# A change to a kernel

A Trainium2 kernel in raw Bass. Each change is traced through the code before it is run; then its result is given, and at the end why.

## The inputs

From the reference program:

~~~python
kernel_name = 'mk_xattn_ffn_d1_seqx_r8_b68cb5'
~~~

The reference program's inputs, by name, type and shape:

~~~text
x: float32 [8, 256, 128]
ctx_1024: float32 [8, 256, 128]
L0_xattn_W_Q: float32 [128, 128]
L0_xattn_W_K: float32 [128, 128]
L0_xattn_W_V: float32 [128, 128]
L0_xattn_W_O: float32 [128, 128]
L0_ffn_Wr: float32 [128, 8]
L0_ffn_br: float32 [8]
L0_ffn_W1: float32 [8, 128, 256]
L0_ffn_b1: float32 [8, 256]
L0_ffn_W2: float32 [8, 256, 128]
L0_ffn_b2: float32 [8, 128]
~~~

## The kernel

This version passes the check below. Parts that the changes do not touch are left out, as marked.

~~~python
from contextlib import ExitStack
import concourse.bass as bass
from concourse import mybir
F32 = mybir.dt.float32
F32R = mybir.dt.float32r
BF16 = mybir.dt.bfloat16
U32 = mybir.dt.uint32
I32 = mybir.dt.int32
ALU = mybir.AluOpType
ACT = mybir.ActivationFunctionType
AX = mybir.AxisListType
# ... lines 12 to 20 stand in the diff
    H, DH = 8, D // 8
    E = br.shape[0]
    HID = 2 * D
    TT = S // P
    NT = B * TT
    HC = HID // P
    PAIRS = H // 2
    UNITS = TT * TT
    HQ = H * P
    BANK = 512
# ... lines 31 to 35 left out
    group_of = {b: g for g, members in enumerate(GROUPS) for b in members}
    region = [len(members) * S for members in GROUPS]
    tiles = [2 * len(members) * TT + E - 1 for members in GROUPS]
    first_tile = [sum(tiles[:g]) for g in range(len(GROUPS))]
    MAXT = -(-max(tiles) // 4) * 4
    BUFS, Y_BUFS, H_BUFS = 6, 6, 3
    with ExitStack() as stack:
        def sb(name, shape, dt=F32):
            return stack.enter_context(nc.sbuf_tensor(name, shape, dt))
        def ps(name, shape, dt=F32):
            return stack.enter_context(nc.psum_tensor(name, shape, dt))
        def sem(name):
            return stack.enter_context(nc.semaphore(name))
        ident = sb("ident", [P, P])
        neg_ident = sb("neg_ident", [P, P], F32R)
# ... lines 51 to 56 stand in the diff
        e_row = [sb(f"e_row{g}", [P, E]) for g in range(len(GROUPS))]
        neg_half = sb("neg_half", [P, 2 * B])
        fill = sb("fill", [P, ROW])
        w_qkvo = sb("w_qkvo", [P, 4, D])
# ... lines 61 to 68 left out
        ln1_neg = sb("ln1_neg", [P, NT])
        ln1_off = sb("ln1_off", [P, NT])
        minus_one = sb("minus_one", [P, NT])
        xn = sb("xn", [P, 3, TT, D])
        xnT = sb("xnT", [P, S])
        q_parts = sb("q_parts", [P, 2, S], F32R)
# ... lines 75 to 81 stand in the diff
        e_sb = sb("e_sb", [P, UNITS, HQ])
        half_sum = sb("half_sum", [P, HQ // 2])
# ... lines 84 to 87 left out
        attn = sb("attn", [P, 2, TT, H, S])
        headsT = sb("headsT", [P, S])
        x1 = sb("x1", [P, NT, D])
        ln2_stats = sb("ln2_stats", [P, TT, 6])
        ln2_mv = sb("ln2_mv", [P, TT, 2])
        ln2_var = sb("ln2_var", [P, TT])
# ... lines 94 to 107 stand in the diff
        pos_f = sb("pos_f", [P, 2, TT])
        pos = sb("pos", [P, 2, NT], U32)
        xg = [nc.dram_tensor(f"xg{g}", (E * region[g], ROW), F32, kind="Internal").ap() for g in range(len(GROUPS))]
        ytok = nc.dram_tensor("ytok", (2 * B * S, D), F32, kind="Internal").ap()
# ... lines 112 to 146 left out
        post_ps = ps("post_ps", [P, BANK])
# ... lines 148 to 160 left out
        k_done, k_hi_made, k_lo_made = sem("k_done"), sem("k_hi_made"), sem("k_lo_made")
        q_spilled, k_spilled, k_spilled2 = sem("q_spilled"), sem("k_spilled"), sem("k_spilled2")
        k_stack_in, q_stack_in = [sem("k_stack_in0"), sem("k_stack_in1")], [sem("q_stack_in0"), sem("q_stack_in1")]
        v_done, v_taken = sem("v_done"), sem("v_taken")
        scores_done, max_made, shifted, exp_made = (
            sem("scores_done"), sem("max_made"), sem("shifted"), sem("exp_made"))
        sum_step = sem("sum_step")
        sum_made = [sem(f"sum_made{u}") for u in range(UNITS)]
# ... lines 169 to 174 stand in the diff
            sem("ln1_off_step"), sem("ln1_off_made"), sem("ln2_off_made"))
        k_low_done, q_low_done = sem("k_low_done"), sem("q_low_done")
        x1T_done, x1T_taken, logits_done, logits_made = (
            sem("x1T_done"), sem("x1T_taken"), sem("logits_done"), sem("logits_made"))
        router_step, chosen_made, rank_done, slot_made, slot_step, pos_made = (
            sem("router_step"), sem("chosen_made"), sem("rank_done"), sem("slot_made"), sem("slot_step"), sem("pos_made"))
        gap_made, count_made, table_step, where_done, where_made = (
            sem("gap_made"), sem("count_made"), sem("table_step"), sem("where_done"), sem("where_made"))
        table_made, dup_step, skip_made = sem("table_made"), sem("dup_step"), sem("skip_made")
        filled = [sem(f"filled{g}") for g in range(len(GROUPS))]
# ... lines 185 to 187 left out
        xg_done, xgT_taken, h_done, relu_made, y_done, ids_made, y_made = (
# ... lines 189 to 193 left out
        def wait(eng, semaphore, n):
            if n > 0:
                eng.wait_ge(semaphore, n)
        def group_end(b):
            return b == GROUPS[group_of[b]][-1]
# ... lines 199 to 201 left out
        def last_of_group(n):
            g, at = group_at(n)
            return first_tile[g] + tiles[g] - 1
        def steps_before(i):
            return sum(FFN_STEPS.get(j, 0) for j in range(i))
# ... lines 207 to 223 stand in the diff
            return h_ps[:, 0:P] if b < EARLY else e_rcp[:, u, :]
        def hidden(n):
            if roomy(n) and n % 2:
# ... lines 227 to 232 left out
        def y_ps(n):
            if roomy(n) and n % 2:
                return score_ps[:, 0, BANK:BANK + P]
            return xy_ps[:, 0:P]
        SLOTS = UNITS * B
        PERIODS = B + 2
        def pool_sums(n):
# ... lines 240 to 246 stand in the diff
        def _(sp):
            def spill_k(b):
                sp.wait_ge(k_hi_made, b + 1)
                sp.wait_ge(k_lo_made, b + 1)
                for part, spilled in enumerate((k_spilled, k_spilled2)):
                    src = k_parts[:, part, :].bitcast(F32).unsqueeze(1).to_broadcast([P, 2, S])
# ... lines 253 to 311 left out
            def copy_rows(b):
                sp.wait_ge(x1n_made, b + 1)
# ... lines 314 to 320 stand in the diff
                        spill_k(b + 2)
                    if u == 2:
                        load_k_stack(b + 2)
# ... lines 324 to 330 stand in the diff
                for m in range(loads_before(n), loads_before(n + 1)):
                    load_tile(m)
# ... lines 333 to 348 left out
            spill_q(1)
            load_k_stack(1)
# ... lines 351 to 357 stand in the diff
            for b in GROUPS[0]:
                load_y(b)
            for n in range(tiles[0] + 8, sum(tiles)):
                load_tile(n)
            for b in GROUPS[0]:
# ... lines 363 to 370 left out
        def _(pe):
# ... lines 372 to 387 left out
            def transpose_xn(b):
# ... lines 389 to 391 left out
                for t in range(TT):
                    mm = nc.tensor.transpose(kv_ps[:, t * P:(t + 1) * P], xn[:, b % 3, t, :], ident[:])
# ... lines 394 to 397 left out
            def project_v(b):
                pe.wait_ge(q_hi_made, max(b + 1, 2))
                pe.wait_ge(q_lo_made, max(b + 1, 2))
                wait(pe, v_taken, b)
                for t in range(TT):
                    mm = nc.tensor.matmul(kv_ps[:, t * P:(t + 1) * P], ctxT[:, b, t * P:(t + 1) * P],
                                          w_qkvo[:, 2, :], start=True, stop=True)
                mm.then_inc(v_done, 1)
            def scores(b, u):
                n, kt, qt = UNITS * b + u, u // TT, u % TT
# ... lines 408 to 411 left out
                for j in range(PAIRS):
                    mm = nc.tensor.matmul(
# ... lines 414 to 417 left out
            def subtract_max(b, u):
                pe.wait_ge(max_made, UNITS * b + u + 1)
                m4 = shift_m[:, u % 2, :].unsqueeze(1).to_broadcast([P, BANK // P, P])
                for half in range(2):
                    mm = nc.tensor.matmul(score_ps[:, u % 2, half * BANK:(half + 1) * BANK], neg_ident[:], m4,
                                          start=False, stop=True, skip_group_check=True)
                mm.then_inc(shifted, 1)
            def head_sum(b, u):
                if not 0 <= b < B or sum_by(b, u) != "pe":
# ... lines 427 to 432 stand in the diff
                mm.then_inc(sum_made[u], 1)
            def attend_values(b):
                pe.wait_ge(attn_made, UNITS * (b + 1))
                pe.wait_ge(v_taken, b + 1)
                wait(pe, slot_made, b)
                if b and group_end(b - 1):
                    pe.wait_ge(count_made, group_of[b - 1] + 1)
                for odd in range(2):
# ... lines 441 to 447 stand in the diff
            def project_out(b):
                pe.wait_ge(heads_taken, b + 1)
                for t in range(TT):
                    mm = nc.tensor.matmul(post_ps[:, t * P:(t + 1) * P], headsT[:, t * P:(t + 1) * P],
                                          w_qkvo[:, 3, :], start=True, stop=True)
                mm.then_inc(wo_done, 1)
            def transpose_x1(b):
                pe.wait_ge(x1_made, b + 1)
                pe.wait_ge(x1n_made, b + 1)
                for t in range(TT):
                    mm = nc.tensor.transpose(post_ps[:, t * P:(t + 1) * P], xrow[:, TT * b + t, 0, 0:D], ident[:])
                mm.then_inc(x1T_done, 1)
            def route(b):
                if b == 0:
                    pe.wait_ge(small_in, 32)
                pe.wait_ge(x1T_taken, b + 1)
                for t in range(TT):
                    mm = nc.tensor.matmul(post_ps[:, t * E:(t + 1) * E], x1T[:, t * P:(t + 1) * P], wr_sb[:],
                                          start=True, stop=True)
                mm.then_inc(logits_done, 1)
            def rank(b):
                g = group_of[b]
                if b == 0:
                    pe.wait_ge(pool_made, 1)
                pe.wait_ge(chosen_made, b + 1)
                at, head = TT * b, TT * GROUPS[g][0]
                nc.tensor.matmul(post_ps[:, 32:32 + TT * E], before[:], chosen[:, at:at + TT, :].rearrange("p t e -> p (t e)"),
                                 start=True, stop=False, skip_group_check=True)
                for t in range(head, at):
                    nc.tensor.matmul(post_ps[:, 32:32 + TT * E], ones[:], chosen[:, t:t + 1, :].to_broadcast([P, TT, E]),
                                     start=False, stop=False, skip_group_check=True)
                nc.tensor.matmul(post_ps[:, 32 + E:32 + 2 * E], ones[:], chosen[:, at, :], start=False, stop=True,
                                 skip_group_check=True).then_inc(rank_done, 1)
                if group_end(b):
                    pe.wait_ge(slot_made, b + 1)
                    for t in range(head, at + TT):
                        mm = nc.tensor.matmul(post_ps[:, 64:64 + E], ones[:], chosen[:, t, :], start=(t == head),
                                              stop=(t == at + TT - 1), skip_group_check=True)
                    mm.then_inc(rank_done, 1)
# ... lines 487 to 509 left out
            def expert_up(n):
                pe.wait_ge(wb_in[n % BUFS], 16 * (n // BUFS + 1))
                pe.wait_ge(xgT_taken, n + 1)
                pe.wait_ge(attn_made, UNITS * EARLY)
                wait(pe, relu_made, n - 1 if roomy(n) and roomy(n - 1) else n)
                for c in range(HC):
                    mm = nc.tensor.matmul(hidden(n)[:, c * P:(c + 1) * P], wb[:, n % BUFS, c * P:(c + 1) * P],
                                          xgT[:, n % 3, :], start=True, stop=True)
                mm.then_inc(h_done, 1)
# ... lines 519 to 525 stand in the diff
                mm.then_inc(y_done, 1)
            def place_table(g):
# ... lines 528 to 530 left out
                for c in range(3):
                    mm = nc.tensor.matmul(table_ps(g)[:, c * MAXT:(c + 1) * MAXT], where_f[:, c:c + 1].to_broadcast([P, P]),
                                          ident[:, 0:MAXT], start=True, stop=True)
                mm.then_inc(where_done, 1)
            def step(k):
                if tile_at(k, 0) is not None:
                    find_experts(tile_at(k, 0))
                    transpose_tile(tile_at(k, 0))
                if tile_at(k, 1) is not None:
                    expert_up(tile_at(k, 1))
                if tile_at(k, 2) is not None:
                    expert_down(tile_at(k, 2))
            def turn(n):
                b, u = divmod(n, UNITS)
                old, done, coming = b - 2, b - 1, b + 2
                if n == TABLE_TURNS[0]:
                    place_table(0)
                elif n == TABLE_TURNS[1]:
                    place_table(1)
                if u == 1:
                    if coming < B:
# ... lines 552 to 566 stand in the diff
                    if coming < B:
                        transpose_xn(coming)
# ... lines 569 to 590 stand in the diff
            project_k(0)
            transpose_xn(0)
# ... lines 593 to 596 left out
            scores(0, 0)
            scores(0, 1)
# ... lines 599 to 605 stand in the diff
        @block.scalar
        def _(act):
            def take(dst, src, done, b, made):
                act.wait_ge(done, b + 1)
                nc.scalar.activation(dst, src, ACT.Copy).then_inc(made, 1)
            def normalise(dst, src, off, rstd, t):
                return nc.scalar.activation(dst, src, ACT.Identity, bias=off[:, t:t + 1], scale=rstd[:, t:t + 1])
            def make_xn(b):
                act.wait_ge(ln1_off_made, 1 if b == 2 else 2)
                wait(act, xnT_done, b - 2)
                for t in range(TT * b, TT * b + TT):
# ... lines 617 to 622 stand in the diff
                op.then_inc(x1n_made, 1)
            def take_k_lo(b):
                act.wait_ge(k_low_done, b - 1)
                nc.scalar.activation(k_parts[:, 1, :], kv_ps[:, 0:S], ACT.Copy).then_inc(k_lo_made, 1)
            def take_q_lo(b):
                act.wait_ge(q_low_done, b - 1)
                nc.scalar.activation(q_parts[:, 1, :], kv_ps[:, 0:S], ACT.Copy).then_inc(q_lo_made, 1)
            def take_k_hi(b):
                wait(act, k_spilled, 16 * b)
                wait(act, k_spilled2, 16 * b)
                take(k_parts[:, 0, :], kv_ps[:, 0:S], k_done, b, k_hi_made)
            def take_xnT(b):
                wait(act, q_done, b)
                take(xnT[:], kv_ps[:, 0:S], xnT_done, b, xnT_taken)
            def take_q_hi(b):
# ... lines 638 to 647 stand in the diff
                act.wait_ge(shifted, n + 1)
                wait(act, attn_made, n - 3)
                nc.scalar.activation(e_sb[:, u, :], score_ps[:, u % 2, :], ACT.Exp, scale=SCALE).then_inc(exp_made, 1)
            def invert_sum(b, u):
# ... lines 652 to 654 left out
                nc.scalar.activation(log_sum[:, u, :], src, ACT.Ln).then_inc(log_made, 1)
# ... lines 656 to 658 left out
            def take_heads(b):
                wait(act, wo_done, b)
                take(headsT[:], post_ps[:, 0:S], av_done, b, heads_taken)
            def take_x1T(b):
                wait(act, logits_done, b)
                take(x1T[:], post_ps[:, 0:S], x1T_done, b, x1T_taken)
# ... lines 665 to 667 left out
            def relu(n):
                act.wait_ge(h_done, n + 1)
                wait(act, y_done, n - H_BUFS + 1)
# ... lines 671 to 674 left out
            def step(k):
                if tile_at(k, 0) is not None:
                    take_xgT(tile_at(k, 0))
# ... lines 678 to 684 stand in the diff
                b, u = divmod(n, UNITS)
# ... lines 686 to 714 stand in the diff
                    if coming < B:
                        take_q_hi(coming)
# ... lines 717 to 723 stand in the diff
            x_rows = x.rearrange("b (t p) d -> p (b t) d", p=P)
            act.dma_start(x_all[:, TT:2 * TT, :], x_rows[:, TT:2 * TT, :]).then_inc(x1_in, 16)
            act.dma_start(ctxT[:, 1, :], ctx_t[1]).then_inc(ctx_in[1], 16)
            act.dma_start(ctxT[:, 2, :], ctx_t[2]).then_inc(ctx_in[2], 16)
            act.dma_start(x_all[:, 2 * TT:NT, :], x_rows[:, 2 * TT:NT, :]).then_inc(x_in, 16)
            act.dma_start(wr_sb[:], wr).then_inc(small_in, 16)
            act.dma_start(br_sb[:], br.unsqueeze(0).to_broadcast([P, E])).then_inc(small_in, 16)
# ... lines 731 to 734 left out
            take_xnT(1)
            take_q_hi(1)
# ... lines 737 to 743 stand in the diff
            for k in range(tiles[0] + 2, sum(tiles) + 4):
                step(k)
        @block.vector
        def _(dve):
# ... lines 748 to 763 left out
            def add_residual(b):
                dve.wait_ge(wo_done, b + 1)
                nc.vector.tensor_tensor(x1[:, TT * b:TT * b + TT, :].rearrange("p t d -> p (t d)"), post_ps[:, 0:S],
                                        x_all[:, TT * b:TT * b + TT, :].rearrange("p t d -> p (t d)"),
                                        ALU.add).then_inc(x1_made, 1)
            def ln2(b):
                dve.wait_ge(x1_made, b + 1)
                for t in range(TT):
                    op = nc.vector.bn_stats(ln2_stats[:, t, :], x1[:, TT * b + t, :])
                op.then_inc(ln2_step, 1)
                dve.wait_ge(ln2_step, 2 * b + 1)
                for t in range(TT):
# ... lines 776 to 782 stand in the diff
                dve.wait_ge(q_hi_made, b + 1)
                nc.vector.tensor_tensor(q_parts[:, 1, :], kv_ps[:, 0:S], q_parts[:, 0, :].bitcast(F32),
                                        ALU.subtract).then_inc(q_lo_made, 1)
            def k_lo(b):
                wait(dve, k_spilled2, 16 * b)
                dve.wait_ge(k_hi_made, b + 1)
                nc.vector.tensor_tensor(k_parts[:, 1, :], kv_ps[:, 0:S], k_parts[:, 0, :].bitcast(F32),
                                        ALU.subtract).then_inc(k_lo_made, 1)
# ... lines 791 to 794 left out
            def head_sum(b, u):
                if sum_by(b, u) != "dve":
                    return
                dve.wait_ge(exp_made, UNITS * b + u + 1)
                nc.vector.tensor_reduce(e_sum[:, u, :], e_sb[:, u, :].rearrange("p (h q) -> p q h", h=H),
                                        AX.X, ALU.add).then_inc(sum_made[u], 1)
            def normalize(b, u):
                kt, qt = u // TT, u % TT
                dve.wait_ge(rcp_made, UNITS * b + u + 1)
                if u == 0:
                    wait(dve, av_done, b - 1)
                nc.vector.tensor_tensor(attn[:, b % 2, kt, :, qt * P:(qt + 1) * P],
                                        e_sb[:, u, :].rearrange("p (h q) -> p h q", h=H),
# ... lines 808 to 840 stand in the diff
                nc.vector.tensor_tensor(slot[:], post_ps[:, 32:32 + TT * E].rearrange("p (t e) -> p t e", e=E),
# ... lines 842 to 852 stand in the diff
                nc.vector.tensor_copy(count[:], post_ps[:, 64:64 + E]).then_inc(count_made, 1)
            def make_table(g):
                steps = iter(range(TABLE_STEPS * g + 1, TABLE_STEPS * (g + 1) + 1))
                def made(op):
                    op.then_inc(table_step, 1)
                    dve.wait_ge(table_step, next(steps))
# ... lines 859 to 889 left out
            def take_table(g):
                dve.wait_ge(where_done, g + 1)
                nc.vector.tensor_copy(where[g][:], table_ps(g)[:, 0:2 * MAXT].rearrange("p (c n) -> p c n", c=2)).then_inc(where_made, 1)
                nc.vector.tensor_scalar(is_dup[:], table_ps(g)[:, 2 * MAXT:3 * MAXT], row_no[:, 0:1], 0.0, ALU.add,
                                        ALU.is_lt).then_inc(dup_step, 1)
                dve.wait_ge(dup_step, g + 1)
                nc.vector.tensor_scalar(skip[g][:], is_dup[:], float(NOWHERE), None, ALU.mult).then_inc(skip_made, 1)
            def give_y(n):
# ... lines 898 to 900 left out
                wait(dve, y_sent[n % Y_BUFS], 16 * (n // Y_BUFS))
                dve.wait_ge(xt_in[n % BUFS], 16 * (n // BUFS + 1))
                nc.vector.tensor_tensor(ids[:, n % Y_BUFS:n % Y_BUFS + 1], xt[:, n % BUFS, D:D + 1].bitcast(U32), skip[g][:, at:at + 1],
                                        ALU.max).then_inc(ids_made, 1)
                dve.wait_ge(y_done, n + 1)
                nc.vector.tensor_tensor(y[:, n % Y_BUFS, :], y_ps(n), wb[:, n % BUFS, B2_AT:B2_AT + D], ALU.add).then_inc(y_made, 1)
            def give_step(k):
                if tile_at(k, 2) is not None:
# ... lines 909 to 914 stand in the diff
                nc.vector.reciprocal(gate1[:, at], gap_exp1[:, at]).then_inc(gate_step, 1)
                dve.wait_ge(gate_step, 2 * g + 2)
                nc.vector.tensor_tensor(gate2[:, at], gate1[:, at], gap_exp[:, at], ALU.mult).then_inc(gates_made, 1)
            def combine(b):
                g = group_of[b]
# ... lines 920 to 935 left out
            def turn(n):
                b, u = divmod(n, UNITS)
                old, done = b - 2, b - 1
                if 0 < n < SLOTS:
# ... lines 940 to 971 stand in the diff
            ln1(0, TT, 0)
# ... lines 973 to 976 left out
            nc.vector.tensor_scalar(neg_ident[:], ident[:], -1.0, None, ALU.mult).then_inc(neg_ident_made, 1)
# ... lines 978 to 981 left out
            nc.vector.memset(v_pad[:], 0.0).then_inc(v_zeroed, 1)
            q_lo(1)
# ... lines 984 to 990 stand in the diff
            make_gates(0)
            make_gates(1)
            for k, n in enumerate(range(tiles[0] + 8, sum(tiles))):
                if k % 2 == 0 and k // 2 < len(GROUPS[0]):
                    combine(GROUPS[0][k // 2])
# ... lines 996 to 999 left out
        def _(pool):
# ... lines 1001 to 1012 left out
            def head_sum(b, u):
                if sum_by(b, u) != "pool":
                    return
                at = 2 * pool_sums(UNITS * b + u)
                pool.wait_ge(exp_made, UNITS * b + u + 1)
                e = e_sb[:, u, :]
                nc.gpsimd.tensor_tensor(half_sum[:], e[:, 0:HQ // 2], e[:, HQ // 2:HQ], ALU.add).then_inc(sum_step, 1)
                pool.wait_ge(sum_step, at + 1)
                nc.gpsimd.tensor_tensor(quarter_sum[:], half_sum[:, 0:HQ // 4], half_sum[:, HQ // 4:HQ // 2],
                                        ALU.add).then_inc(sum_step, 1)
                pool.wait_ge(sum_step, at + 2)
                nc.gpsimd.tensor_tensor(e_sum[:, u, :], quarter_sum[:, 0:P], quarter_sum[:, P:2 * P],
                                        ALU.add).then_inc(sum_made[u], 1)
            def ln2_end(b):
                pool.wait_ge(ln2_var_made, b + 1)
                wait(pool, x1n_made, b)
                nc.gpsimd.tensor_tensor(ln2_rstd[:], ln2_var[:], neg_half[:, 0:TT], ALU.pow).then_inc(ln2_rstd_made, 1)
# ... lines 1030 to 1045 stand in the diff
            def send_y(n):
                pool.wait_ge(ids_made, n + 1)
                pool.wait_ge(y_made, n + 1)
                nc.gpsimd.indirect_dma_start(
                    ytok, bass.IndirectOffsetOnAxis(ap=ids[:, n % Y_BUFS:n % Y_BUFS + 1], axis=0), y[:, n % Y_BUFS, :], None,
                    bounds_check=2 * B * S - 1, oob_is_err=False).then_inc(y_sent[n % Y_BUFS], 16)
            def send_step(k):
                if tile_at(k, 2) is not None:
# ... lines 1054 to 1070 stand in the diff
            nc.gpsimd.memset(ident[:], 0.0).then_inc(ident_zeroed, 1)
            pool.wait_ge(ident_zeroed, 1)
            nc.gpsimd.affine_select(out=ident[:], in_=ident[:], compare_op=ALU.not_equal, fill=1.0, base=0,
                                    pattern=[[-1, P]], channel_multiplier=1).then_inc(ident_made, 1)
# ... lines 1075 to 1082 left out
            nc.gpsimd.affine_select(out=before[:], in_=ones[:], compare_op=ALU.is_gt, fill=0.0, base=0,
                                    pattern=[[1, P]], channel_multiplier=-1).then_inc(const_step, 1)
            nc.gpsimd.affine_select(out=tri[:], in_=tri[:], compare_op=ALU.is_ge, fill=0.0, base=0,
                                    pattern=[[1, E], [-1, E]], channel_multiplier=0).then_inc(const_step, 1)
            nc.gpsimd.iota(fill[:, D:D + 1].bitcast(I32), pattern=[[0, 1]], base=NOWHERE,
                           channel_multiplier=1).then_inc(const_step, 1)
            ln1_rest(2 * TT, 3 * TT, 2)
            ln1_rest(3 * TT, NT, 3)
            for n in range(2 * B):
                c, b = n // B, n % B
                op = nc.gpsimd.iota(xrow[:, TT * b:TT * b + TT, c, D].bitcast(I32), pattern=[[P, TT]],
                                    base=c * B * S + b * S, channel_multiplier=1)
# ... lines 1095 to 1100 stand in the diff
                nc.gpsimd.iota(e_row[g][:], pattern=[[region[g], E]], base=0, channel_multiplier=0,
                               allow_small_or_imprecise_dtypes=True)
# ... lines 1103 to 1109 stand in the diff
def kernel(x, ctx_1024, L0_xattn_W_Q, L0_xattn_W_K, L0_xattn_W_V, L0_xattn_W_O, L0_ffn_Wr, L0_ffn_br,
           L0_ffn_W1, L0_ffn_b1, L0_ffn_W2, L0_ffn_b2):
# ... lines 1112 to 1114 left out
    E, HID = L0_ffn_b1.shape
# ... lines 1116 to 1141 left out
~~~

## The check

Each version is built for the chip and then run in the instruction-level simulator with its race detector on. The run must end, and the outputs must be finite and agree with the reference within bounds. A version can fail by a data race, a semaphore race, a deadlock, NaN or inf, wrong values, a read of memory that it has not written, or a refusal by the build. The simulator fills memory that was never written with NaN and refuses most reads of bytes that still belong to an earlier tile.

## Change 1, to the kernel above

~~~diff
--- before.py
+++ after.py
@@ -12,9 +12,10 @@
 P = 128
 EPS = 1e-5
 GROUPS = ((0, 1, 2, 3), (4, 5, 6, 7))
-FFN_STEPS = {26: 2, 27: 2, 28: 2, 29: 2, 30: 2, 31: 2, 32: 2, 33: 2, 34: 1, 35: 1, 36: 2, 37: 2, 38: 2, 39: 1}
+FFN_STEPS = {27: 2, 29: 2, 31: 3, 32: 1, 33: 2, 34: 2, 35: 2, 36: 1, 37: 1, 38: 2, 39: 1, 40: 6}
 EARLY = 6
-HEAD_SUMS = (("pe", "pool", "pe", "pool"),) * EARLY + (("pool", "dve", "pool", "dve"),) * 2
+HEAD_SUMS = (("pool", "pe", "pool", "pe"),) * 8
+LATE_NORM = 5
 NOWHERE = 1 << 16
 def build(nc, x, ctx_t, w_attn, wr, br, w_experts, w2_experts, out):
     B, S, D = x.shape
@@ -51,6 +52,7 @@
         before = sb("before", [P, P], BF16)
         ones = sb("ones", [P, P], BF16)
         iota8 = sb("iota8", [P, E])
+        iota8_u = sb("iota8_u", [P, E], U32)
         row_no = sb("row_no", [P, 1])
         tri = sb("tri", [P, E, E])
         at_k = sb("at_k", [P, E])
@@ -75,7 +77,7 @@
         k_parts = sb("k_parts", [P, 2, S], F32R)
         k_stack = sb("k_stack", [P, 2, PAIRS, S], F32R)
         q_stack = sb("q_stack", [P, 2, PAIRS, 2, S], F32R)
-        v_pad = sb("v_pad", [P, 3, TT, H, 32])
+        v_pad = sb("v_pad", [P, 4, TT, H, 32])
         q_scratch = nc.dram_tensor("q_scratch", (2, P, 2, S), F32, kind="Internal").ap()
         k_scratch = nc.dram_tensor("k_scratch", (2, 2, P, 2, S), F32, kind="Internal").ap()
         shift_m = sb("shift_m", [P, 2, P], F32R)
@@ -94,14 +96,14 @@
         ln2_rstd = sb("ln2_rstd", [P, TT])
         ln2_neg = sb("ln2_neg", [P, TT])
         ln2_off = sb("ln2_off", [P, TT])
+        ln2_log = sb("ln2_log", [P, TT])
         xrow = sb("xrow", [P, NT, 2, ROW])
         x1T = sb("x1T", [P, S])
         logits = sb("logits", [P, TT, E])
-        top8 = sb("top8", [P, TT, 8])
+        top8 = sb("top8", [P, NT, 8])
         top8_at = sb("top8_at", [P, TT, 8], U32)
-        top2_at = sb("top2_at", [P, 2, TT])
         gap = sb("gap", [P, NT])
-        onehot = sb("onehot", [P, 2, TT, E])
+        onehot = sb("onehot", [P, 2, TT, E], BF16)
         chosen = sb("chosen", [P, NT, E], BF16)
         slot = sb("slot", [P, TT, E])
         slot_of = sb("slot_of", [P, 2, TT, E])
@@ -169,6 +171,7 @@
         log_made, rcp_made, attn_made = sem("log_made"), sem("rcp_made"), sem("attn_made")
         av_done, heads_taken, wo_done, x1_made = (
             sem("av_done"), sem("heads_taken"), sem("wo_done"), sem("x1_made"))
+        ln2_log_made = sem("ln2_log_made")
         ln2_step, ln2_var_made, ln2_neg_made, ln2_rstd_made, x1n_made, xrow_made = (
             sem("ln2_step"), sem("ln2_var_made"), sem("ln2_neg_made"), sem("ln2_rstd_made"), sem("x1n_made"), sem("xrow_made"))
         ln1_off_step, ln1_off_made, ln2_off_made = (
@@ -207,17 +210,19 @@
         def steps_in(i):
             return range(steps_before(i), steps_before(i + 1))
         FREE = tiles[0]
-        assert steps_before(UNITS * (B + 2)) == tiles[0] + 2
+        assert sum(FFN_STEPS.values()) == tiles[0] + 2
         def tile_at(step, lag):
             g = 0 if step < tiles[0] + 2 else 1
             at = step - lag - (tiles[0] + 2) * g
             return first_tile[g] + at if 0 <= at < tiles[g] else None
         def roomy(n):
             return n >= FREE
-        def mid_step(i):
-            return steps_in(i)[0:1]
-        def late_steps(i):
-            return steps_in(i)[1:]
+        def slot_of_step(k):
+            return next(i for i in sorted(FFN_STEPS) if k in steps_in(i))
+        def downs_before(i):
+            return max(0, min(tiles[0], steps_before(i) - 2))
+        def last_pe_sum(i):
+            return max(m for m in range(min(i, SLOTS)) if sum_by(m // UNITS, m % UNITS) == "pe")
         def sum_by(b, u):
             return HEAD_SUMS[b][u]
         def rcp_at(b, u):
@@ -240,7 +245,8 @@
             return sum(1 for k in range(n) if sum_by(k // UNITS, k % UNITS) == "pool")
         def table_ps(g):
             return kv_ps if g == 0 else post_ps
-        TABLE_TURNS = (UNITS * (GROUPS[0][-1] + 3), UNITS * (GROUPS[1][-1] + 2) + 3)
+        TURNS = UNITS * PERIODS + 2
+        TABLE_TURNS = (UNITS * (GROUPS[0][-1] + 3) + 2, UNITS * (GROUPS[1][-1] + 3))
         FIRST_LOADS = min(FFN_STEPS) - 1
         block = stack.enter_context(nc.Block())
         @block.sync
@@ -314,7 +320,7 @@
                 sp.dma_start(xrow[:, TT * b:TT * b + TT, 1, 0:D], xrow[:, TT * b:TT * b + TT, 0, 0:D]).then_inc(xrow_made, 16)
             def turn(n):
                 b, u = divmod(n, UNITS)
-                if u == 1 and 0 <= b - 2 < B:
+                if u == 2 and 0 <= b - 2 < B:
                     copy_rows(b - 2)
                 if b + 2 < B:
                     if u == 1:
@@ -324,7 +330,7 @@
                     if u == 3:
                         spill_q(b + 2)
                         load_q_stack(b + 2)
-                if n == UNITS:
+                if n == 2 * UNITS:
                     load_weights()
                 elif n == 3 * UNITS:
                     prefill(1)
@@ -351,7 +357,7 @@
             load_q_stack(1)
             sp.dma_start(ctxT[:, 3:B, :], ctx_t[3:B].rearrange("b d s -> d b s")).then_inc(ctx_rest_in, 16)
             prefill(0)
-            for n in range(UNITS * PERIODS + 1):
+            for n in range(TURNS):
                 turn(n)
             for n in range(tiles[0], tiles[0] + 8):
                 load_tile(n)
@@ -427,6 +433,7 @@
                     return
                 pe.wait_ge(exp_made, UNITS * b + u + 1)
                 wait(pe, log_made, UNITS * b + u - 1)
+                wait(pe, y_made, downs_before(UNITS * b + u + 1))
                 for h in range(H):
                     mm = nc.tensor.matmul(xy_ps[:, 0:P], ident[:], e_sb[:, u, h * P:(h + 1) * P],
                                           start=(h == 0), stop=(h == H - 1))
@@ -441,7 +448,7 @@
                     for kt in range(TT):
                         for g in range(PAIRS):
                             h = 2 * g + odd
-                            mm = nc.tensor.matmul(post_ps[32 * g:32 * g + 32, 0:S], v_pad[:, b % 3, kt, h, :],
+                            mm = nc.tensor.matmul(post_ps[32 * g:32 * g + 32, 0:S], v_pad[:, b % 4, kt, h, :],
                                                   attn[:, b % 2, kt, h, :], start=(odd == 0 and kt == 0),
                                                   stop=(odd == 1 and kt == TT - 1))
                 mm.then_inc(av_done, 1)
@@ -519,7 +526,8 @@
             def expert_down(n):
                 pe.wait_ge(relu_made, n + 1)
                 wait(pe, y_made, n - 1 if roomy(n) and roomy(n - 1) else n)
-                pe.wait_ge(log_made, UNITS * EARLY)
+                if not roomy(n):
+                    pe.wait_ge(log_made, last_pe_sum(slot_of_step(n + 2)) + 1)
                 for c in range(HC):
                     mm = nc.tensor.matmul(y_ps(n), hT[:, n % H_BUFS, c, :], weights(n, c),
                                           start=(c == 0), stop=(c == HC - 1))
@@ -552,15 +560,17 @@
                         low_k(coming)
                 elif u == 2:
                     if 0 <= old < B:
-                        rank(old)
+                        transpose_x1(old)
                 elif u == 3:
                     if coming < B:
                         low_q(coming)
+                    if 0 <= old < B:
+                        rank(old)
                 if n < SLOTS:
                     subtract_max(b, u)
                 if u == 0:
                     if 0 <= old < B:
-                        transpose_x1(old)
+                        project_out(old)
                     if coming < B:
                         project_k(coming)
                 elif u == 1:
@@ -569,22 +579,18 @@
                 elif u == 2:
                     if coming < B:
                         project_q(coming)
+                    if 0 <= old < B:
+                        route(old)
+                else:
+                    if coming < B:
+                        project_v(coming)
                     if 0 <= done < B:
                         attend_values(done)
-                else:
-                    if 0 <= done < B:
-                        project_out(done)
-                    if coming < B:
-                        project_v(coming)
                 if 0 < n <= SLOTS:
                     head_sum((n - 1) // UNITS, (n - 1) % UNITS)
-                for k in mid_step(n):
-                    step(k)
                 if n + 2 < SLOTS:
                     scores((n + 2) // UNITS, (n + 2) % UNITS)
-                if u == 0 and 0 <= old < B:
-                    route(old)
-                for k in late_steps(n):
+                for k in steps_in(n):
                     step(k)
             pe.wait_ge(ident_made, 1)
             pe.wait_ge(wq_in, 16)
@@ -599,7 +605,7 @@
             project_v(0)
             project_v(1)
             pe.wait_ge(neg_ident_made, 1)
-            for n in range(UNITS * PERIODS + 1):
+            for n in range(TURNS):
                 turn(n)
             for k in range(tiles[0] + 2, sum(tiles) + 4):
                 step(k)
@@ -617,6 +623,12 @@
                     op = normalise(xn[:, b % 3, t - TT * b, :], x_all[:, t, :], ln1_off, ln1_rstd, t)
                 op.then_inc(xn_made, 1)
             def make_x1n(b):
+                if b >= LATE_NORM:
+                    act.wait_ge(ln2_var_made, b + 1)
+                    nc.scalar.activation(ln2_log[:], ln2_var[:], ACT.Ln).then_inc(ln2_log_made, 1)
+                    act.wait_ge(ln2_log_made, b + 1 - LATE_NORM)
+                    nc.scalar.activation(ln2_rstd[:], ln2_log[:], ACT.Exp, scale=-0.5).then_inc(ln2_rstd_made, 1)
+                    return
                 act.wait_ge(ln2_off_made, b + 1)
                 for t in range(TT):
                     op = normalise(xrow[:, TT * b + t, 0, 0:D], x1[:, TT * b + t, :], ln2_off, ln2_rstd, t)
@@ -638,10 +650,10 @@
                 wait(act, q_spilled, 16 * b)
                 take(q_parts[:, 0, :], kv_ps[:, 0:S], q_done, b, q_hi_made)
             def take_v(b):
-                wait(act, av_done, b - 2)
+                wait(act, av_done, b - 3)
                 if b == 0:
                     act.wait_ge(v_zeroed, 1)
-                dst = v_pad[:, b % 3].rearrange("p k (j o) (a d) -> p (k j) (o a) d", o=2, d=DH)[:, :, 0:4:3, :]
+                dst = v_pad[:, b % 4].rearrange("p k (j o) (a d) -> p (k j) (o a) d", o=2, d=DH)[:, :, 0:4:3, :]
                 take(dst, kv_ps[:, 0:S].rearrange("p (n o d) -> p n o d", o=2, d=DH), v_done, b, v_taken)
             def exponentiate(b, u):
                 n = UNITS * b + u
@@ -678,7 +690,7 @@
                 if tile_at(k, 1) is not None:
                     relu(tile_at(k, 1))
             def gates_exp(g):
-                act.wait_ge(gap_made, GROUPS[g][-1] + 1)
+                act.wait_ge(gap_made, g + 1)
                 at = slice(TT * GROUPS[g][0], TT * GROUPS[g][-1] + TT)
                 nc.scalar.activation(gap_exp[:, at], gap[:, at], ACT.Exp).then_inc(gap_exp_made, 1)
             def turn(n):
@@ -686,29 +698,30 @@
                 old, done, coming = b - 2, b - 1, b + 2
                 if u == 0:
                     if 0 <= old < B:
-                        make_x1n(old)
+                        take_heads(old)
                 elif u == 1:
                     if coming < B:
                         take_k_lo(coming)
+                elif u == 2:
+                    if 0 <= old < B:
+                        take_x1T(old)
                 elif u == 3:
-                    if 0 <= done < B:
-                        take_heads(done)
                     if coming < B:
                         take_q_lo(coming)
                 if n < SLOTS:
                     exponentiate(b, u)
-                if u == 0 and 0 <= old < B:
-                    take_x1T(old)
                 if 2 <= n < SLOTS + 2:
                     invert_sum((n - 2) // UNITS, (n - 2) % UNITS)
-                for k in mid_step(n):
-                    step(k)
                 if u == 0:
                     if coming < B:
                         take_k_hi(coming)
                     if b + 3 < B:
                         make_xn(b + 3)
+                    if LATE_NORM <= old < B:
+                        make_x1n(old)
                 elif u == 1:
+                    if 0 <= old < LATE_NORM:
+                        make_x1n(old)
                     if coming < B:
                         take_xnT(coming)
                 elif u == 2:
@@ -717,7 +730,7 @@
                 else:
                     if coming < B:
                         take_v(coming)
-                for k in late_steps(n):
+                for k in steps_in(n):
                     step(k)
             act.dma_start(w_qkvo[:], w_attn).then_inc(wq_in, 16)
             nc.scalar.preload_act_table_set("natural_log_exp_and_others")
@@ -737,7 +750,7 @@
             make_xn(2)
             take_v(0)
             take_v(1)
-            for n in range(UNITS * PERIODS + 1):
+            for n in range(TURNS):
                 turn(n)
             gates_exp(0)
             gates_exp(1)
@@ -776,7 +789,7 @@
                     op = nc.vector.bn_aggr(ln2_mv[:, t, :], ln2_stats[:, t, :])
                 op.then_inc(ln2_step, 1)
                 dve.wait_ge(ln2_step, 2 * b + 2)
-                wait(dve, ln2_off_made, b)
+                wait(dve, x1n_made, b)
                 nc.vector.tensor_scalar(ln2_var[:], ln2_mv[:, :, 1], EPS, None, ALU.add).then_inc(ln2_var_made, 1)
                 nc.vector.tensor_scalar(ln2_neg[:], ln2_mv[:, :, 0], -1.0, None, ALU.mult).then_inc(ln2_neg_made, 1)
             def q_lo(b):
@@ -808,33 +821,33 @@
                                         rcp_at(b, u).unsqueeze(1).to_broadcast([P, H, P]),
                                         ALU.mult).then_inc(attn_made, 1)
             def choose_experts(b):
-                at = 5 * b
                 if b == 0:
                     dve.wait_ge(small_in, 32)
                     dve.wait_ge(pool_made, 1)
+                at, here = 3 * b, slice(TT * b, TT * b + TT)
                 dve.wait_ge(logits_done, b + 1)
                 nc.vector.tensor_tensor(logits[:], post_ps[:, 0:TT * E].rearrange("p (t e) -> p t e", e=E),
                                         br_sb[:].unsqueeze(1).to_broadcast([P, TT, E]), ALU.add).then_inc(logits_made, 1)
                 dve.wait_ge(logits_made, b + 1)
                 for t in range(TT):
-                    op = nc.vector.max(top8[:, t, :], logits[:, t, :])
+                    op = nc.vector.max(top8[:, TT * b + t, :], logits[:, t, :])
                 op.then_inc(router_step, 1)
                 dve.wait_ge(router_step, at + 1)
                 for t in range(TT):
-                    op = nc.vector.max_index(top8_at[:, t, :], top8[:, t, :], logits[:, t, :])
+                    op = nc.vector.max_index(top8_at[:, t, :], top8[:, TT * b + t, :], logits[:, t, :])
                 op.then_inc(router_step, 1)
-                nc.vector.tensor_tensor(gap[:, TT * b:TT * b + TT], top8[:, :, 1], top8[:, :, 0],
-                                        ALU.subtract).then_inc(gap_made, 1)
                 dve.wait_ge(router_step, at + 2)
-                nc.vector.tensor_copy(top2_at[:], top8_at[:, :, 0:2].rearrange("p t c -> p c t")).then_inc(router_step, 1)
+                nc.vector.tensor_tensor(onehot[:], iota8_u[:].unsqueeze(1).unsqueeze(1).to_broadcast([P, 2, TT, E]),
+                                        top8_at[:, :, 0:2].rearrange("p t c -> p c t").unsqueeze(3).to_broadcast([P, 2, TT, E]),
+                                        ALU.is_equal).then_inc(router_step, 1)
                 dve.wait_ge(router_step, at + 3)
-                for c in range(2):
-                    nc.vector.tensor_tensor(onehot[:, c], iota8[:].unsqueeze(1).to_broadcast([P, TT, E]),
-                                            top2_at[:, c, :].unsqueeze(2).to_broadcast([P, TT, E]),
-                                            ALU.is_equal).then_inc(router_step, 1)
-                dve.wait_ge(router_step, at + 5)
-                nc.vector.tensor_tensor(chosen[:, TT * b:TT * b + TT, :], onehot[:, 0], onehot[:, 1],
-                                        ALU.add).then_inc(chosen_made, 1)
+                nc.vector.tensor_tensor(chosen[:, here, :], onehot[:, 0], onehot[:, 1], ALU.add).then_inc(chosen_made, 1)
+            def make_x1n(b):
+                dve.wait_ge(ln2_rstd_made, b + 1)
+                for t in range(TT):
+                    op = nc.vector.tensor_scalar(xrow[:, TT * b + t, 0, 0:D], x1[:, TT * b + t, :], ln2_mv[:, t, 0:1],
+                                                 ln2_rstd[:, t:t + 1], ALU.subtract, ALU.mult)
+                op.then_inc(x1n_made, 1)
             def take_rank(b):
                 g = group_of[b]
                 dve.wait_ge(rank_done, b + 1 + sum(1 for c in range(b) if group_end(c)))
@@ -842,11 +855,11 @@
                                         e_row[g][:].unsqueeze(1).to_broadcast([P, TT, E]), ALU.add).then_inc(slot_made, 1)
             def place_rows(b):
                 dve.wait_ge(slot_made, b + 1)
-                for c in range(2):
-                    nc.vector.tensor_tensor(slot_of[:, c], onehot[:, c], slot[:], ALU.mult).then_inc(slot_step, 1)
-                dve.wait_ge(slot_step, 3 * b + 2)
+                nc.vector.tensor_tensor(slot_of[:], onehot[:], slot[:].unsqueeze(1).to_broadcast([P, 2, TT, E]),
+                                        ALU.mult).then_inc(slot_step, 1)
+                dve.wait_ge(slot_step, 2 * b + 1)
                 nc.vector.tensor_reduce(pos_f[:], slot_of[:], AX.X, ALU.add).then_inc(slot_step, 1)
-                dve.wait_ge(slot_step, 3 * b + 3)
+                dve.wait_ge(slot_step, 2 * b + 2)
                 nc.vector.tensor_copy(pos[:, :, TT * b:TT * b + TT], pos_f[:]).then_inc(pos_made, 1)
             def take_count(g):
                 dve.wait_ge(rank_done, GROUPS[g][-1] + 1 + g + 1)
@@ -909,6 +922,7 @@
                     give_y(tile_at(k, 2))
             def make_gates(g):
                 at = slice(TT * GROUPS[g][0], TT * GROUPS[g][-1] + TT)
+                nc.vector.tensor_tensor(gap[:, at], top8[:, at, 1], top8[:, at, 0], ALU.subtract).then_inc(gap_made, 1)
                 dve.wait_ge(gap_exp_made, g + 1)
                 nc.vector.tensor_scalar(gap_exp1[:, at], gap_exp[:, at], 1.0, None, ALU.add).then_inc(gate_step, 1)
                 dve.wait_ge(gate_step, 2 * g + 1)
@@ -940,32 +954,31 @@
                     head_max(b, u)
                 if n == 1:
                     ln1(3 * TT, NT, 3)
-                if 0 < n <= SLOTS:
-                    head_sum((n - 1) // UNITS, (n - 1) % UNITS)
-                for k in late_steps(n - 1):
+                for k in steps_in(n - 1):
                     give_step(k)
+                if u == 3 and 0 <= old < B:
+                    take_rank(old)
+                elif n == TABLE_TURNS[0]:
+                    take_table(0)
+                elif n == TABLE_TURNS[1]:
+                    take_table(1)
                 if 3 <= n < SLOTS + 3:
                     normalize((n - 3) // UNITS, (n - 3) % UNITS)
-                if u == 1 and 0 <= old < B:
+                if u == 0 and 0 <= old < B:
+                    add_residual(old)
+                    ln2(old)
+                if u == 1 and LATE_NORM <= old < B:
+                    make_x1n(old)
+                if n == TABLE_TURNS[0] - 1:
+                    make_table(0)
+                if u == 2 and 0 <= old < B:
                     choose_experts(old)
-                if u == 2 and 0 <= old < B:
-                    take_rank(old)
+                if u == 3 and 0 <= old < B:
                     place_rows(old)
                     if group_end(old):
                         take_count(group_of[old])
                     if old == GROUPS[1][-1]:
                         make_table(1)
-                if u == 3 and 0 <= done < B:
-                    add_residual(done)
-                    ln2(done)
-                if n == TABLE_TURNS[0] - 1:
-                    make_table(0)
-                elif n == TABLE_TURNS[0]:
-                    take_table(0)
-                elif n == TABLE_TURNS[1]:
-                    take_table(1)
-                for k in mid_step(n):
-                    give_step(k)
             TABLE_STEPS = 14
             nc.vector.memset(q_stack[:, 0].bitcast(F32), 0.0).then_inc(q_zeroed[0], 1)
             dve.wait_ge(x0_in, 16)
@@ -984,7 +997,7 @@
             dve.wait_ge(x_in, 16)
             ln1(2 * TT, 3 * TT, 2)
             head_max(0, 0)
-            for n in range(UNITS * PERIODS + 1):
+            for n in range(TURNS):
                 turn(n)
             for n in range(tiles[0], tiles[0] + 8):
                 give_y(n)
@@ -1030,16 +1043,14 @@
                 pool.wait_ge(ln2_rstd_made, b + 1)
                 pool.wait_ge(ln2_neg_made, b + 1)
                 nc.gpsimd.tensor_tensor(ln2_off[:], ln2_neg[:], ln2_rstd[:], ALU.mult).then_inc(ln2_off_made, 1)
-            def send_rows(b, t):
+            def send_rows(b):
                 g = group_of[b]
-                if t == 0:
-                    if b == GROUPS[g][0]:
-                        pool.wait_ge(filled[g], 16)
-                    pool.wait_ge(pos_made, b + 1)
-                    pool.wait_ge(x1n_made, b + 1)
-                    pool.wait_ge(xrow_made, 16 * (b + 1))
-                at = TT * b + t
-                for c in range(2):
+                if b == GROUPS[g][0]:
+                    pool.wait_ge(filled[g], 16)
+                pool.wait_ge(pos_made, b + 1)
+                pool.wait_ge(x1n_made, b + 1)
+                pool.wait_ge(xrow_made, 16 * (b + 1))
+                for at, c in [(t, c) for t in range(TT * b, TT * b + TT) for c in range(2)]:
                     nc.gpsimd.indirect_dma_start(
                         xg[g], bass.IndirectOffsetOnAxis(ap=pos[:, c, at:at + 1], axis=0), xrow[:, at, c, :], None,
                     ).then_inc(sent[g], 16)
@@ -1054,17 +1065,13 @@
                     send_y(tile_at(k, 2))
             def turn(n):
                 b, u = divmod(n, UNITS)
-                if u == 0 and 0 <= b - 2 < B:
+                if u == 0 and 0 <= b - 3 < B:
+                    send_rows(b - 3)
+                if u == 1 and 0 <= b - 2 < LATE_NORM:
                     ln2_end(b - 2)
                 if 0 < n <= SLOTS:
                     head_sum((n - 1) // UNITS, (n - 1) % UNITS)
-                if u == 3 and 0 <= b - 2 < B:
-                    send_rows(b - 2, 0)
-                if u == 0 and 0 <= b - 3 < B:
-                    send_rows(b - 3, 1)
-                for k in late_steps(n - 1):
-                    send_step(k)
-                for k in mid_step(n):
+                for k in steps_in(n - 1):
                     send_step(k)
             nc.gpsimd.memset(neg_half[:], -0.5).then_inc(neg_half_made, 1)
             nc.gpsimd.memset(minus_one[:], -1.0).then_inc(neg_half_made, 1)
@@ -1095,6 +1102,7 @@
             op.then_inc(ids_placed, 1)
             nc.gpsimd.iota(iota8[:], pattern=[[1, E]], base=0, channel_multiplier=0,
                            allow_small_or_imprecise_dtypes=True)
+            nc.gpsimd.iota(iota8_u[:].bitcast(I32), pattern=[[1, E]], base=0, channel_multiplier=0)
             nc.gpsimd.iota(at_k[:], pattern=[[P, E]], base=0, channel_multiplier=0,
                            allow_small_or_imprecise_dtypes=True)
             for g in range(len(GROUPS)):
@@ -1103,7 +1111,7 @@
             nc.gpsimd.iota(row_no[:], pattern=[[0, 1]], base=0, channel_multiplier=1,
                            allow_small_or_imprecise_dtypes=True).then_inc(pool_made, 1)
             pool.wait_ge(ids_placed, 1)
-            for n in range(UNITS * PERIODS + 1):
+            for n in range(TURNS):
                 turn(n)
             for n in range(tiles[0], sum(tiles)):
                 send_y(n)
~~~

### Trace

1. The hunks in order.
- FFN_STEPS, HEAD_SUMS: new step slots; every head sum at u=1,3 is "pe" (xy_ps), at u=0,2 "pool". LATE_NORM=5.
- New tiles iota8_u and ln2_log; v_pad has 4 slots; top8 spans NT; onehot becomes BF16; top2_at goes. New semaphore ln2_log_made.
- The assert, slot_of_step, downs_before, last_pe_sum; TURNS=42, TABLE_TURNS=(26, 40).
- SP: copy_rows moves to u=2, load_weights to turn 8.
- PE: head_sum waits on y_made; expert_down waits on a computed log_made; project_out, transpose_x1, route, rank and attend_values move.
- ACT: make_x1n has a late branch (Ln, then Exp); take_v waits av_done b-3; gates_exp waits gap_made g+1; the turn is reordered.
- DVE: ln2 waits x1n_made; choose_experts is shortened and loses the gap; make_x1n is new; place_rows is merged; make_gates now forms the gap; the turn is reordered.
- Pool: send_rows becomes one call; iota8_u is added; the turn is reordered.

2. Counts. The new FFN_STEPS sum is 2+2+3+1+2+2+2+1+1+2+1+6 = 25. The old sum of 25 equals tiles[0]+2, so tiles[0]=23, and the new assert holds. Key 40 has 6 steps. PE and ACT run them in turn 40; DVE and Pool run steps_in(40) in turn 41, the last of range(42).

3. Can expert_down's wait on the log deadlock? ACT takes the log of unit n-2 in turn n, before its steps. PE in odd turn 27 waits for last_pe_sum(27)=25, log_made 26, which ACT reaches in turn 27 before its steps. Turns 29 and 31 behave alike. In turn 32 the wait is log_made 32, met by ACT in turn 33. Turn 32 has one step, and its transpose and expert_up precede the expert_down, so ACT can finish turn 32. Turns 33 and later need unit 31, which ACT takes in turn 33 before its steps. No cycle here.

4. Does a PE sum overwrite an unread y in xy_ps? head_sum(n-1) runs in PE turn n and waits y_made for downs_before(n), every down of earlier turns. DVE gives those with `for k in steps_in(n - 1)` after head_max(n), whose scores PE issued in turn n-2. The previous PE sum is two units back, and `log_made, UNITS * b + u - 1` covers it. Both hazards are closed.

5. post_ps order for sequence old: attend_values at u=3 of the period before, then take_heads and project_out at u=0, transpose_x1 and route at u=2, rank at u=3. project_out waits heads_taken. transpose_x1 waits x1_made, after add_residual has read. route waits x1T_taken; rank waits chosen_made, after the logits were read. attend_values waits slot_made and, past a group end, count_made. Each overwrite has its wait.

6. LN2, two writers on x1n_made and ln2_rstd_made. ACT raises x1n_made to 5, Pool raises ln2_rstd_made to 5. DVE's ln2(5) passes `wait(dve, x1n_made, b)` at 5 before it writes ln2_var, and ACT's rstd for 5 waits ln2_var_made 6. So the later increments follow all earlier ones. The same wait protects ln2_var, ln2_neg, ln2_rstd and ln2_log. ln2_mv is read after `ln2_step, 2 * b + 2`. DVE make_x1n takes two F32 [P,1] scalars, which satisfies the shared-dtype rule on the Trainium skill's page on VectorE.

7. v_pad: slot b%4 was last read by attend_values(b-4), and av_done b-3 shows that one done. The memset still covers the whole tile. Growth is about 2 KiB in v_pad and 448 B in top8; the total cannot be formed from the printed lines.

8. Router: three increments per b match at=3b. iota8_u is written on Pool before the iota that raises pool_made, which DVE waits on. The comparison uses 0..7, exact in FP32, and onehot values 0 and 1 are exact in BF16. The patterns have three free dimensions each. place_rows makes two slot_step increments per b, matching 2b+1 and 2b+2. Nothing wrong in the values.

9. The moved gap. Before, choose_experts raised gap_made once per b, eight in all during the turns. That increment is removed. The only printed one is now in make_gates(g): `nc.vector.tensor_tensor(gap[:, at], top8[:, at, 1], top8[:, at, 0], ALU.subtract).then_inc(gap_made, 1)`. Who waits? ACT's gates_exp(g): `act.wait_ge(gap_made, g + 1)`. Does DVE reach make_gates(0) without ACT passing gates_exp(0)?

10. ACT's tail: turns 0..41, `gates_exp(0)`, `gates_exp(1)`, then `for k in range(tiles[0] + 2, sum(tiles) + 4): step(k)`, that is k from 25. DVE's tail: turns 0..41, `for n in range(tiles[0], tiles[0] + 8): give_y(n)`, that is n=23..30, and only then `make_gates(0)`.

11. give_y(23) has `dve.wait_ge(y_done, n + 1)`, so y_done 24. PE raises that in expert_down(23), which has `pe.wait_ge(relu_made, n + 1)`, so relu_made 24. Tile 23 is first_tile[1]; tile_at(k,1) returns 23 for k=26, and no step below 25 names a group-1 tile. So relu(23) is ACT's step(26), behind gates_exp(0) on the same in-order queue.

12. Could another increment free it? At the end of the turns gap_made is 0, since choose_experts no longer touches it. ACT waits for 1. DVE waits for y_done 24 and PE for relu_made 24, with relu_made at 23. Each waits on the next: ACT on DVE, DVE on PE, PE on ACT. Even make_gates(1) follows make_gates(0), so no later code helps. The cycle depends on no timing.

13. Remaining places: Pool's send_rows(7) falls in turn 40 and its xrow_made comes from SP turn 38. TABLE_TURNS[1]=40 follows make_table(1) in DVE turn 39. Those advance. loads_before is left out and nothing rests on it.

14. Weighing: steps 3 to 8 leave no race or wrong value on the printed lines. The cycle of steps 10 to 12 is certain on every schedule once the turns end. The forecast is a hang with ACT on gap_made, DVE on y_done and PE on relu_made.

Verdict before the run: it deadlocks (chance of passing: 2 in 100).

### Result

The version deadlocked.

~~~text
DeadlockException: Deadlock detected!
simulate(): machine quiescent with 8 timeline(s) still parked — deadlock:
  Core 0: DVE waits for PE, PE waits for ACT, ACT waits for DVE.
  Core 0: DVE is stuck at I-5591 (TensorTensor, kernel.py:919): y_done (Sem207) is 23 and must be >= 24. PE I-3419 (Matmult, kernel.py:532) would add 1, but comes 14 instructions after I-3392, where PE is stuck; 22 more instructions would add to it.
  Core 0: PE is stuck at I-3392 (EventSemaphore, just before kernel.py:523): xgT_taken (Sem204) is 23 and must be >= 24. ACT I-4778 (Activation, kernel.py:616) would add 1, but comes 3 instructions after I-4773, where ACT is stuck; 22 more instructions would add to it.
  Core 0: ACT is stuck at I-4773 (Activation, kernel.py:695): gap_made (Sem178) is 0 and must be >= 1. DVE I-5627 (TensorTensor, kernel.py:925) would add 1, but comes 22 instructions after I-5591, where DVE is stuck; 1 more instruction would add to it.
  Core 0: PL is stuck at I-6198 (RegisterMove, just before kernel.py:1060): y_made (Sem209) is 23 and must be >= 24. DVE I-5591 (TensorTensor, kernel.py:919) would add 1, but DVE is stuck at it; 22 more instructions would add to it.
  Core 0: SP is stuck at I-6448 (FusedRegOps, just before kernel.py:301): y_made (Sem209) is 23 and must be >= 24. DVE I-5591 (TensorTensor, kernel.py:919) would add 1, but DVE is stuck at it; 22 more instructions would add to it.
~~~

## Trying a fix

Trace steps 9 to 12 found the cycle: gap_made (Sem178) is 0 at ACT's line, y_done (Sem207) is 23 at DVE's. PE stands one wait earlier than forecast, on xgT_taken (Sem204), 23 of 24. The subtraction must precede DVE's `give_y` tail; once over `NT` columns suffices.

~~~diff
--- before.py
+++ after.py
@@ -691,5 +691,5 @@
                     relu(tile_at(k, 1))
             def gates_exp(g):
-                act.wait_ge(gap_made, g + 1)
+                act.wait_ge(gap_made, 1)
                 at = slice(TT * GROUPS[g][0], TT * GROUPS[g][-1] + TT)
                 nc.scalar.activation(gap_exp[:, at], gap[:, at], ACT.Exp).then_inc(gap_exp_made, 1)
@@ -923,5 +923,4 @@
             def make_gates(g):
                 at = slice(TT * GROUPS[g][0], TT * GROUPS[g][-1] + TT)
-                nc.vector.tensor_tensor(gap[:, at], top8[:, at, 1], top8[:, at, 0], ALU.subtract).then_inc(gap_made, 1)
                 dve.wait_ge(gap_exp_made, g + 1)
                 nc.vector.tensor_scalar(gap_exp1[:, at], gap_exp[:, at], 1.0, None, ALU.add).then_inc(gate_step, 1)
@@ -1000,4 +999,5 @@
             for n in range(TURNS):
                 turn(n)
+            nc.vector.tensor_tensor(gap[:], top8[:, :, 1], top8[:, :, 0], ALU.subtract).then_inc(gap_made, 1)
             for n in range(tiles[0], tiles[0] + 8):
                 give_y(n)
~~~

After its turns DVE forms every gap without waiting for PE or ACT, so `gates_exp(0)` and `gates_exp(1)` both pass at gap_made 1 and ACT reaches step 25. All `top8` columns are written by turn 38, and DVE has already waited on router_step for them. No tile grows, and the count has one increment. The remaining risk is a fault in the tail that the deadlock hid, or a value error seen only at the final comparison. Chance of passing: 85 in 100.

The patched version passed the check.

The pass confirms the cure: `gap_made` reaches 1 before `give_y(23)`. The patched version was not run on a chip. It gives up the per-group subtraction for one over all `NT` columns; no other printed place shows the slip. The first cause is wrong in "one wait earlier than forecast": `expert_up(23)` still has its `attn_made` wait and a `relu_made` wait for 23 ahead of `expert_down(23)`'s for 24.

## Why change 1 failed

The rule comes from the code: DVE and ACT each issue in order, and an increment placed after a blocked wait never happens. Before the change, `choose_experts` raised `gap_made` eight times during the turns, so the same tail order was harmless.

A chip run (not run) would hang too: the Trainium skill's page on hangs names an unsatisfiable set of semaphore waits as a cause, and these waits depend on no timing.

The trace in hindsight. The forecast was right, by steps 9 to 11 and the cycle of step 12. Two statements are false. Step 12, "PE for relu_made 24", repeated in step 14 as "PE on relu_made": PE stops earlier, in `expert_up(23)`, at its `xgT_taken` wait. Step 3, "PE in odd turn 27 waits for last_pe_sum(27)=25": turn 27 holds steps 0 and 1, which have no `expert_down`; the first is in step 2, in turn 29, waiting for `log_made` 28. The deadlocked run settles that all engines get through the turns, so the `log_made` waits there do not deadlock. The patched version's pass settles, for this check, that no race or wrong value was hidden behind the stall.

To carry over. When an increment moves later in an engine's instruction stream, list each engine's instructions in issue order and check that no wait now ahead of the moved increment needs, directly or through another engine, work that the waiting engine issues after its own wait.
